# A change to a kernel

A Trainium2 kernel in Tile. Each change is traced through the code before it is run; then its result is given, and at the end why.

## The kernel

This version passes the check below. Parts that the changes do not touch are left out, as marked.

~~~python
from collections import deque
from contextlib import ExitStack
import numpy as np
import concourse.bass as bass
import concourse.tile as tile
from concourse import mybir
from concourse.masks import make_identity
from concourse._compat import with_exitstack
F32 = mybir.dt.float32
BF16 = mybir.dt.bfloat16
I32 = mybir.dt.int32
AF = mybir.ActivationFunctionType
ALU = mybir.AluOpType
AX = mybir.AxisListType
PSUM = bass.MemoryType.PSUM
P = 128
IB = 512
TB = IB // P
WB = 2 * IB
OWN, OWN4 = 704, 576
LN_EPS = 1e-5
ALPHA = 0.2
E_MAX = 60.0
GAP = 64.0
@with_exitstack
def adj_resnorm_d4(ctx: ExitStack, tc: tile.TileContext, x_in, xT_in, adj, adjT, w0g, w0gT, a0, w1a, b1a,
                   w1b, b1b, w2, w2T, att_src, att_dst, b2, w3s, w3n, out):
    nc = tc.nc
    N, F = x_in.shape
    NT = N // P
    NB = N // IB
    NW = N // WB
    HID = w1a.shape[2]
    HH = HID // P
    H = att_src.shape[1]
    FO = F // H
    const = ctx.enter_context(tc.tile_pool(name="const", bufs=1))
    state = ctx.enter_context(tc.tile_pool(name="state", bufs=1))
    small = ctx.enter_context(tc.tile_pool(name="small", bufs=3))
    def load_const(src, shape, name):
        t = const.tile(shape, F32, name=name)
        nc.scalar.dma_start(t, src)
        return t
    x = state.tile([P, NT, F], F32, name="x")
    xT = state.tile([P, N], F32, name="xT")
# ... lines 46 to 50 left out
    B1A, B1B, W2 = [const.tile(shape, F32, name=name) for name, shape in (("B1A", [P, HH]), ("B1B", [P, 1]), ("W2", [P, F]))]
    ATS, ATD, B2R = [const.tile(shape, F32, name=name) for name, shape in (("ATS", [P, 1]), ("ATD", [P, 1]), ("B2R", [P, F]))]
    W2S = const.tile([P, F + H], F32, name="W2S")
    W3 = const.tile([P, 2, F], F32, name="W3")
    ident = const.tile([P, P], F32, name="ident")
    make_identity(nc, ident)
    eps = const.tile([P, 1], F32, name="eps")
    nc.vector.memset(eps, LN_EPS)
    ones = const.tile([P, 1], F32, name="ones")
    nc.vector.memset(ones, 1.0)
    rdeg = const.tile([P, NT], F32, name="rdeg")
    mv = const.tile([P, NT, 2], F32, name="mv")
    es = const.tile([P, NT, H], F32, name="es")
    cs = const.tile([P, NT, H], F32, name="cs")
    deg = const.tile([P, NT, NW + 1], F32, name="deg")
    flag = const.tile([1, 1], I32, name="flag")
    WD = const.tile([P, 96], F32, name="WD")
    selD = const.tile([96, H, P], BF16, name="selD")
    def later_inputs():
        for t, src in ((B1A, b1a), (B1B, b1b), (W2, w2), (ATS, att_src.rearrange("o h f -> (h f) o")),
                       (ATD, att_dst.rearrange("o h f -> (h f) o")), (B2R, b2.to_broadcast([P, F])), (W2S[:, 0:F], w2T),
                       (W3[:, 0, :], w3n), (W3[:, 1, :], w3s)):
            tc.keep_in_program_order(nc.sync.dma_start(t, src))
    def later_constants(psum, name):
        with tc.tile_pool(name="setup", bufs=1) as pool:
            att = pool.tile([P, 2, H], F32, name="att")
            nc.vector.memset(att, 0.0)
            for h in range(H):
                hp = slice(h * FO, (h + 1) * FO)
                for s, v in enumerate((ATS, ATD)):
                    tc.keep_in_program_order(nc.vector.tensor_copy(att[hp, s, h:h + 1], v[hp, :]))
            nc.vector.memset(WD, 0.0)
            pw = psum.tile([P, 2, H], F32, name=name)
            nc.tensor.matmul(pw, W2, att.rearrange("p s h -> p (s h)"), start=True, stop=True)
            nc.vector.tensor_copy(W2S[:, F:F + H], pw[:, 0, :])
            for part in range(3):
                nc.vector.tensor_copy(WD[:, 32 * part:32 * part + H], pw[:, 1, :])
            rows = pool.tile([96, H], F32, name="rows")
            nc.vector.tensor_reduce(rows, ident[0:96, :].rearrange("p (q c) -> p c q", q=4)[:, 0:H, 0:3], AX.X, ALU.add)
            nc.vector.tensor_copy(selD, rows[:, :, None].to_broadcast([96, H, P]))
            tc.keep_in_program_order(nc.vector.tensor_tensor(W3[:, 1, :], W3[:, 1, :], ident, ALU.add))
            mean = pool.tile([P, P], F32, name="mean")
            nc.vector.memset(mean, 1.0 / F)
            pw = psum.tile([P, 2 * F], F32, name=name)
            nc.tensor.matmul(pw, mean, W3.rearrange("p s f -> p (s f)"), start=True, stop=True)
            nc.vector.tensor_sub(W3.rearrange("p s f -> p (s f)"), W3.rearrange("p s f -> p (s f)"), pw)
    def chunk(pool, src, ib, c, name="chunk"):
        t = pool.tile([P, TB, IB], F32, name=name)
        nc.sync.dma_start(t, src[ib, c])
        return t
    def transpose4(pool, name, src):
        p = pool.tile([P, TB, P], F32, name=name)
        for k in range(TB):
            nc.tensor.transpose(p[:, k, :], src(k), ident)
        return p
    def stats(r, t):
        st = small.tile([P, 6], F32, name="st")
        nc.vector.bn_stats(st, r)
        nc.vector.bn_aggr(mv[:, t, :], st)
    def normalize(r, ts):
        s = small.tile([P, len(ts)], F32, name="rstd")
        nc.scalar.activation(s, mv[:, ts[0]:ts[-1] + 1, 1], AF.Sqrt, bias=eps)
        nc.vector.reciprocal(s, s)
        for k, t in enumerate(ts):
            nc.vector.tensor_scalar(r[:, k, :], r[:, k, :], mv[:, t, 0:1], s[:, k:k + 1],
                                    op0=ALU.subtract, op1=ALU.mult)
    def normalize_x(g, pool, name):
        normalize(x[:, g * TB:(g + 1) * TB, :], range(g * TB, (g + 1) * TB))
        p = transpose4(pool, name, lambda k: x[:, g * TB + k, :])
        nc.scalar.copy(xT[:, g * IB:(g + 1) * IB], p.rearrange("p k i -> p (k i)"))
    def layer0_general(ps_acc, ps_tr, ps_mm):
        nc.scalar.dma_start(xT, xT_in)
        nc.scalar.dma_start(x, x_in.rearrange("(t p) f -> p t f", p=P))
        with tc.tile_pool(name="g0", bufs=1) as l0:
            hw = state.tile([P, NT, F], F32, name="hw", tag="v")
            ep = l0.tile([P, N], F32, name="ep")
            em = l0.tile([P, N], F32, name="em")
            with tc.tile_pool(name="g0a", bufs=2) as l0a, tc.tile_pool(name="g0ld", bufs=4) as ld:
                u = l0a.tile([P, NT, 2], F32, name="u", bufs=1)
                for g in range(NB):
                    blk = slice(g * IB, (g + 1) * IB)
                    pT = ps_acc.tile([P, IB], F32, name="pacc")
                    nc.tensor.matmul(pT, W0, xT[:, blk], start=True, stop=True)
                    hwT = l0a.tile([P, IB], F32, name="hwT")
                    nc.scalar.copy(hwT, pT)
                    pn = ps_mm.tile([P, TB, F], F32, name="pmm")
                    for k in range(TB):
                        nc.tensor.matmul(pn[:, k, :], xT[:, g * IB + k * P:g * IB + (k + 1) * P], W0,
                                         start=True, stop=True)
                    nc.vector.tensor_copy(hw[:, g * TB:(g + 1) * TB, :], pn)
                    pu = ps_tr.tile([P, TB, 2], F32, name="ptr")
                    for k in range(TB):
                        nc.tensor.matmul(pu[:, k, :], hwT[:, k * P:(k + 1) * P], A0, start=True, stop=True)
                    nc.vector.tensor_copy(u[:, g * TB:(g + 1) * TB, :], pu)
                up = l0a.tile([P, NT, 2, 3], BF16, name="up", bufs=1)
                un = l0a.tile([P, NT, 2, 3], BF16, name="un", bufs=1)
# ... lines 147 to 152 left out
                sel = l0a.tile([6, 2, P], F32, name="sel", bufs=1)
                nc.vector.memset(sel, 0.0)
                nc.vector.memset(sel[0:3, 0, :], 1.0)
                nc.vector.tensor_scalar(sel[:, 1, :], sel[:, 0, :], -1.0, 1.0, op0=ALU.mult, op1=ALU.add)
                for ib in range(NB):
                    pe = ps_acc.tile([6, IB], F32, name="pacc")
                    for c in range(NB):
                        a = chunk(ld, adjT, ib, c)
                        pos = l0a.tile([P, TB, IB], BF16, name="pos")
                        neg = l0a.tile([P, TB, IB], BF16, name="neg")
                        nc.vector.tensor_scalar(pos, a, 0.0, None, op0=ALU.is_gt)
                        nc.vector.tensor_scalar(neg, a, 0.0, None, op0=ALU.is_lt)
                        for k in range(TB):
                            jt = c * TB + k
                            nc.tensor.matmul(pe, up[:, jt].rearrange("p s t -> p (s t)"), pos[:, k, :],
                                             start=jt == 0, stop=False)
                            nc.tensor.matmul(pe, un[:, jt].rearrange("p s t -> p (s t)"), neg[:, k, :],
                                             start=False, stop=jt == NT - 1)
                    parts = l0a.tile([6, IB], F32, name="parts")
                    nc.scalar.copy(parts, pe)
                    for s, e in ((0, ep), (1, em)):
                        pb = ps_mm.tile([P, IB], F32, name="pmm")
                        nc.tensor.matmul(pb, sel[:, s, :], parts, start=True, stop=True)
                        blk = e[:, ib * IB:(ib + 1) * IB]
                        nc.scalar.copy(blk, pb)
                        nc.vector.scalar_tensor_tensor(blk, blk, ALPHA, blk, op0=ALU.mult, op1=ALU.max)
                lo = l0a.tile([P, 2], F32, name="lo", bufs=1)
                nc.vector.tensor_reduce(lo[:, 0:1], ep, AX.X, ALU.min)
                nc.vector.tensor_reduce(lo[:, 1:2], em, AX.X, ALU.min)
                nc.vector.tensor_tensor(lo[:, 0:1], lo[:, 0:1], lo[:, 1:2], ALU.min)
                for e in (ep, em):
                    nc.vector.tensor_scalar(e, e, lo[:, 0:1], GAP, op0=ALU.subtract, op1=ALU.add)
            with tc.tile_pool(name="g0r", bufs=2) as l0r:
                for t in range(NT):
                    a = l0r.tile([P, N], F32, name="arow")
                    nc.sync.dma_start(a.rearrange("p (w i) -> p w i", w=NW), adj[:, t // 2, :, t % 2, :].rearrange("w p i -> p w i"))
                    s = l0r.tile([P, N], F32, name="s")
                    m = small.tile([P, 1], F32, name="m")
                    mq = small.tile([P, 4], F32, name="mq")
                    nc.vector.scalar_tensor_tensor(s, a, 0.0, ep, op0=ALU.is_gt, op1=ALU.mult)
                    for h in range(4):
                        q = slice(h * N // 4, (h + 1) * N // 4)
                        sn = l0r.tile([P, N // 4], F32, name="sn")
                        nc.vector.scalar_tensor_tensor(sn, a[:, q], 0.0, em[:, q], op0=ALU.is_lt, op1=ALU.mult)
                        nc.vector.tensor_tensor_reduce(s[:, q], s[:, q], sn, 1.0, 0.0, ALU.add, ALU.max,
                                                       accum_out=mq[:, h:h + 1])
                    nc.vector.tensor_reduce(m, mq, AX.X, ALU.max)
                    nc.vector.tensor_scalar_mul(m, m, -1.0)
                    z = small.tile([P, 1], F32, name="zr")
# ... lines 202 to 204 left out
                    gT = l0r.tile([P, NT, P], F32, name="gT", bufs=1)
                    po = ps_acc.tile([P, F], F32, name="pacc")
# ... lines 207 to 209 left out
                    for jt in range(NT):
                        nc.tensor.matmul(po, gT[:, jt, :], hw[:, jt, :], start=jt == 0, stop=jt == NT - 1)
                    nc.vector.scalar_tensor_tensor(x[:, t, :], po, z, x[:, t, :], op0=ALU.mult, op1=ALU.add)
                    stats(x[:, t, :], t)
            for g in range(NB):
                normalize_x(g, ps_tr, "ptr")
    def layer0(ld, ps_acc, ps_tr, ps_mm):
        with tc.tile_pool(name="l0", bufs=1) as l0, tc.tile_pool(name="l0w", bufs=2) as l0w, \
                tc.tile_pool(name="l0k", bufs=3) as l0k, \
                tc.tile_pool(name="ps_den", bufs=2, space=PSUM) as ps_den:
            hw = state.tile([P, NT, F], F32, name="hw", tag="v")
            numT = state.tile([P, N], F32, name="numT", tag="yn")
            edges = xT
            u = l0.tile([P, NT, 2], F32, name="u")
            both = l0.tile([P, NT, 32], BF16, name="both")
            xp = l0.tile([P, NT, 32], BF16, name="xp")
            e = l0.tile([P, NT], F32, name="e")
            xe = l0.tile([P, NT], F32, name="xe")
            den = l0.tile([P, NT], F32, name="den")
            bad = l0.tile([P, NB * NB + 2], F32, name="bad")
            sel = l0.tile([P, 2], F32, name="sel")
            nc.vector.memset(both, 0.0)
            nc.vector.memset(xp, 0.0)
            for col in range(2):
                nc.vector.tensor_reduce(sel[:, col:col + 1],
                                        ident.rearrange("p (q c) -> p q c", q=4)[:, :, 3 * col:3 * col + 3],
                                        AX.XY, ALU.add)
            def split3(dst, col, v):
                for part in range(3):
                    nc.vector.tensor_copy(dst[:, :, col + part], v)
                    if part < 2:
                        nc.vector.tensor_sub(v, v, dst[:, :, col + part])
            def masks(a, pinned=False):
                pos = l0w.tile([P, TB, IB], BF16, name="pos", bufs=5)
                r = nc.vector.tensor_scalar(pos, a, 0.0, None, op0=ALU.is_gt)
                if pinned:
                    tc.keep_in_program_order(r)
                return pos
            nought = l0.tile([P, P], BF16, name="nought")
            nc.vector.memset(nought, 0.0)
            def keep_busy(moving, n):
                idle = ps_tr.tile([P, IB], F32, name="ptr")
                for k in range(n):
                    nc.tensor.matmul(idle, nought, moving(k), start=True, stop=True)
            keep_busy(lambda k: xp.rearrange("p t c -> p (t c)")[:, 0:IB], 28)
            WA = l0.tile([P, F + 4], F32, name="WA")
            nc.vector.memset(WA[:, F + 2:F + 4], 0.0)
            pw = ps_mm.tile([P, 2], F32, name="pmm")
            nc.tensor.matmul(pw, W0T, A0, start=True, stop=True)
            nc.vector.tensor_copy(WA[:, 0:F], W0)
            nc.vector.tensor_copy(WA[:, F:F + 2], pw)
            begun = []
            for g in range(NB):
                for half in range(2):
                    two = slice(g * TB + 2 * half, g * TB + 2 * half + 2)
                    pn = ps_mm.tile([P, 2, F + 4], F32, name="pmm")
                    for k in range(2):
                        t = g * TB + 2 * half + k
                        nc.tensor.matmul(pn[:, k, :], xT[:, t * P:(t + 1) * P], WA, start=True, stop=True)
                    nc.vector.tensor_copy(u[:, two, :], pn[:, :, F:F + 2])
                    nc.vector.tensor_copy(hw[:, two, :], pn[:, :, 0:F])
                if g % 2:
                    a = chunk(ld, adjT, 0, 3 + g // 2)
                    begun.append((a, masks(a, True)))
                if g % 4 == 3:
                    half = slice((g - 3) * TB, (g + 1) * TB)
                    split3(both[:, half, :], 0, u[:, half, 0])
            def count_bad(a, n):
                junk = l0w.tile([P, TB, IB], mybir.dt.float8e4, name="junk", bufs=1)
                nc.scalar.activation(junk, a, AF.Relu, scale=-1.0, accum_out=bad[:, n:n + 1], saturate=False)
            ordered = []
            def in_order(r):
                if ordered:
                    if ordered[-1] is not None:
                        tc.add_manual_dep(r.ins, ordered[-1].ins.name, mybir.DependencyInfo(
                            mybir.DependencyClass.NoSync, mybir.DependencyReason.DATA), reason="in_order")
                    ordered.append(r)
            def edge_sums(pe, pos, j, wgt, first, last):
                for k in range(TB):
                    in_order(nc.tensor.matmul(pe[32 * k:32 * k + 32, :], wgt[:, j * TB + k, :], pos[:, k, :],
                                              start=first, stop=last))
            def columns(parts):
                pc = ps_tr.tile([P, TB, 2], F32, name="ptr")
                for k in range(TB):
                    nc.tensor.matmul(pc[:, k, :], parts[:, k * P:(k + 1) * P], sel, start=True, stop=True)
                return pc
            def product(p, j, a, first, last):
                for k in range(TB):
                    in_order(nc.tensor.matmul(p, hw[:, j * TB + k, :], a[:, k, :], start=first and k == 0,
                                              stop=last and k == TB - 1))
            def diagonal_sums(i, p, pe, a, pos):
                edge_sums(pe, pos, i, xp, True, True)
                nc.scalar.copy(edges[:, i * IB:(i + 1) * IB], pe)
            def diagonal_product(i, p, pe, a, pos):
                product(p, i, a, i == 0, True)
                nc.scalar.copy(numT[:, i * IB:(i + 1) * IB], p)
            def add(i, p, pe):
                for acc, part in ((numT, p), (edges, pe)):
                    blk = acc[:, i * IB:(i + 1) * IB]
                    nc.vector.tensor_add(blk, part, blk)
            def above_sums(i, kept):
                pe = ps_mm.tile([P, IB], F32, name="pmm")
                for n, (j, a) in enumerate(kept):
                    edge_sums(pe, masks(a), j, xp, n == 0, n == len(kept) - 1)
                blk = edges[:, i * IB:(i + 1) * IB]
                nc.vector.tensor_add(blk, pe, blk)
            def above_products(i, kept):
                p = ps_acc.tile([P, IB], F32, name="pacc")
                for n, (j, a) in enumerate(kept):
                    product(p, j, a, n == 0, n == len(kept) - 1)
                blk = numT[:, i * IB:(i + 1) * IB]
                nc.vector.tensor_add(blk, p, blk)
            def scores(i, pe):
                tb = slice(i * TB, (i + 1) * TB)
                parts = l0w.tile([P, IB], F32, name="parts", bufs=1)
                (nc.vector.tensor_copy if i < 4 else nc.scalar.copy)(parts, pe)
                sums = columns(parts)
                nc.vector.tensor_copy(e[:, tb], sums[:, :, 0])
                nc.vector.tensor_copy(den[:, tb], sums[:, :, 1])
                nc.vector.scalar_tensor_tensor(e[:, tb], e[:, tb], ALPHA, e[:, tb], op0=ALU.mult, op1=ALU.max)
                nc.vector.tensor_scalar(xe[:, tb], e[:, tb], -E_MAX, E_MAX, op0=ALU.max, op1=ALU.min)
                nc.scalar.activation(xe[:, tb], xe[:, tb], AF.Exp)
                nc.vector.tensor_mul(hw[:, tb, :], hw[:, tb, :], xe[:, tb][:, :, None].to_broadcast([P, TB, F]))
                split3(xp[:, tb, :], 3, xe[:, tb])
                nc.vector.tensor_copy(both[:, tb, 3:6], xp[:, tb, 3:6])
            rest = None
            kept = {}
            for i in range(3):
                p = None
                pe = ps_den.tile([P, IB], F32, name="pden")
                order = [*range(i + 3, NB), *range(i - 1), i + 1, i + 2, *range(max(i - 1, 0), i + 1)]
                kept[i], known = [], []
                for n, j in enumerate(order):
# ... lines 343 to 355 left out
                    count_bad(a, i * NB + n)
                    if n == 1 and rest:
                        diagonal_product(*rest)
                        diagonal_sums(*rest)
                    if n == 2 and i == 2:
                        above_sums(0, kept[0][:1])
                        above_products(0, kept[0][:1])
                    if j <= i and p is None and n > 0:
                        p = ps_acc.tile([P, IB], F32, name="pacc")
                    if j < i:
                        known.append((j, a))
                    while n > 0 and known:
                        j, a = known.pop(0)
                        product(p, j, a, j == 0, False)
                scores(i, pe)
                rest = (i, p, pe, own, pos)
            kept[0] = kept[0][1:]
            waiting = []
            ordered.append(None)
            for i in range(3, NB):
                if i == 4:
# ... lines 377 to 379 left out
                pe = ps_den.tile([P, IB], F32, name="pden")
                p = None
                def sums_of(i, j, pe, first, last, pool=None, name="chunk"):
                    a = chunk(pool or ld, adjT, i, j, name)
                    pos = masks(a)
                    edge_sums(pe, pos, j, both, first, last)
                    count_bad(a, i * NB + j)
                    return j, a, pos
                last_sums = i == NB - 1
                groups = [first[:2], first[2:4], [*first[4:], i - 1, i]]
                if len(groups[2]) > 3:
                    groups = [first[:3], first[3:5], [*first[5:], i - 1, i]]
                for g, group in enumerate(groups):
                    if g == 0 and waiting:
                        for n, j in enumerate(waiting):
                            kept[i - 1].append(sums_of(i - 1, j, rest[2], False, n == len(waiting) - 1, l0k, f"keep{j - i + 1}")[:2])
                        scores(i - 1, rest[2])
                    got = [sums_of(i, j, pe, j == first[0], last_sums and j == i) for j in group]
                    if g == 1:
                        diagonal_sums(*rest)
                        above_sums(i - 3, kept[i - 3])
                        diagonal_product(*rest)
                    if g == 0:
                        p = ps_acc.tile([P, IB], F32, name="pacc")
                    for n, (j, a, pos) in enumerate(got):
                        if j < i:
                            product(p, j, a, j == 0, False)
                        if g == 1 and n == 0:
                            above_products(i - 3, kept.pop(i - 3))
                    if g == 2:
                        rest = (i, p, pe, got[-1][1], got[-1][2])
                waiting = list(range(i + 1, min(i + 3, NB)))
                if i == 5:
                    later_inputs()
                if i == 7:
                    later_constants(ps_mm, "pmm")
            scores(NB - 1, rest[2])
            last = NB * NB
            nc.vector.tensor_reduce(bad[:, last:last + 1], e, AX.X, ALU.max)
            nc.vector.tensor_scalar(bad[:, last:last + 1], bad[:, last:last + 1], E_MAX, None, op0=ALU.is_gt)
            nc.vector.tensor_reduce(bad[:, last + 1:last + 2], e, AX.X, ALU.min)
            nc.vector.tensor_scalar(bad[:, last + 1:last + 2], bad[:, last + 1:last + 2], -E_MAX, None, op0=ALU.is_lt)
            def finish(i):
                tb = slice(i * TB, (i + 1) * TB)
                nc.vector.tensor_add(den[:, tb], columns(edges[:, i * IB:(i + 1) * IB])[:, :, 1], den[:, tb])
                z = small.tile([P, TB], F32, name="z")
                nc.vector.tensor_scalar_max(z, den[:, tb], 1e-27)
                nc.vector.reciprocal(z, z)
                nc.vector.scalar_tensor_tensor(z, den[:, tb], 0.0, z, op0=ALU.is_gt, op1=ALU.mult)
                q = transpose4(ps_tr, "ptr", lambda k: numT[:, (i * TB + k) * P:(i * TB + k + 1) * P])
                for k in range(TB):
                    t = i * TB + k
                    nc.vector.scalar_tensor_tensor(x[:, t, :], q[:, k, :], z[:, k:k + 1], x[:, t, :],
                                                   op0=ALU.mult, op1=ALU.add)
                    stats(x[:, t, :], t)
                normalize_x(i, ps_tr, "ptr")
# ... lines 436 to 438 left out
            for g in range(0, len(again), 3):
                got = []
                for i, j in again[g:g + 3]:
                    a = chunk(ld, adjT, i, j)
                    if j == i + 3:
                        rows[i] = ps_den.tile([P, IB], F32, name="pden"), None
                    edge_sums(rows[i][0], masks(a), j, xp, j == i + 3, j == NB - 1)
                    got.append((i, j, a))
                if g == 3:
                    diagonal_sums(*rest)
                if g in (6, 9):
                    above_sums(NB - 5 + g // 3, kept[NB - 5 + g // 3])
                for i, j, a in got:
                    if j == i + 3:
                        rows[i] = rows[i][0], ps_acc.tile([P, IB], F32, name="pacc")
                    product(rows[i][1], j, a, j == i + 3, j == NB - 1)
                    if j == NB - 1:
                        add(i, rows[i][1], rows[i][0])
                        todo.append(i)
                    elif todo:
                        finished.append(todo.pop(0))
                        finish(finished[-1])
                if g == 3:
                    diagonal_product(*rest)
                    todo.append(NB - 1)
                if g in (6, 9):
                    above_products(NB - 5 + g // 3, kept[NB - 5 + g // 3])
                    todo.append(NB - 5 + g // 3)
            for i in todo:
                finish(i)
                finished.append(i)
            total = small.tile([P, 2], F32, name="total")
            nc.vector.tensor_reduce(total[:, 0:1], bad, AX.X, ALU.add)
            nc.vector.tensor_scalar(total[:, 1:2], total[:, 0:1], 0.0, None, op0=ALU.not_equal)
            pb = ps_mm.tile([1, 2], F32, name="pmm")
            nc.tensor.matmul(pb, ones, total, start=True, stop=True)
            nc.vector.tensor_copy(flag, pb[:, 1:2])
        return finished
    def network(usual):
        with ExitStack() as whole:
            enter = lambda **kw: whole.enter_context(tc.tile_pool(reuse_waits="tile", **kw))
            with ExitStack() as first, ExitStack() as l1h_pool:
                ps_acc, ps_tr, ps_mm = [first.enter_context(tc.tile_pool(name=n, bufs=2, space=PSUM, reuse_waits="tile"))
                                        for n in ("ps_acc", "ps_tr", "ps_mm")]
# ... lines 483 to 488 left out
                dv = state.tile([96, N], BF16, name="dv")
                l1w = l1h_pool.enter_context(tc.tile_pool(name="l1w", bufs=2, reuse_waits="tile"))
                l1h = l1h_pool.enter_context(tc.tile_pool(name="l1h", bufs=1, reuse_waits="tile"))
                W1A = l1h.tile([P, 3, HID], F32, name="W1A")
                nc.scalar.dma_start(W1A, w1a.rearrange("k p f -> p k f"))
                W1B = l1h.tile([P, 3 * HH, F], F32, name="W1B")
                nc.scalar.dma_start(W1B, w1b.rearrange("k (h p) f -> p (k h) f", p=P))
                def elu(dst, p, bias):
                    r = l1w.tile([P, IB], F32, name="elu_r")
                    n = l1w.tile([P, IB], F32, name="elu_n")
                    nc.scalar.activation(r, p, AF.Relu, bias=bias)
                    nc.vector.tensor_scalar(n, p, bias, 0.0, op0=ALU.add, op1=ALU.min)
                    nc.scalar.activation(n, n, AF.Exp)
                    nc.vector.scalar_tensor_tensor(dst, n, -1.0, r, op0=ALU.add, op1=ALU.add)
                def propagate(stationary, order=range(NB), beside=None):
                    for ib in range(NB):
                        p = ps_acc.tile([P, IB], F32, name="pacc")
                        for n, c in enumerate(order):
                            a = chunk(ld, adjT, ib, c)
                            for k in range(TB):
                                nc.tensor.matmul(p, stationary(c * TB + k), a[:, k, :], start=n == 0 and k == 0,
                                                 stop=n == NB - 1 and k == TB - 1)
                            if beside and n == 0:
                                beside(p, ib)
                        yield ib, slice(ib * IB, (ib + 1) * IB), p
                t1 = state.tile([P, NT, F], F32, name="t1", tag="yn")
                t1T = l1h.tile([P, N], F32, name="t1T")
                hT = l1h.tile([P, HH, N], F32, name="hT")
                wd = l1h.tile([P, HH, F], F32, name="wd")
                nc.vector.tensor_sub(wd, W1B[:, 0:HH, :], W1B[:, 2 * HH:3 * HH, :])
                w2x = l1h.tile([P, HH, F], F32, name="w2x")
# ... lines 520 to 524 left out
                v = state.tile([P, NT, F], F32, name="v")
                for ib, blk, p in propagate(lambda jt: t1[:, jt, :]):
                    t2T = l1w.tile([P, IB], F32, name="t2T")
                    nc.vector.scalar_tensor_tensor(t2T, p, 2.0, xT[:, blk], op0=ALU.mult, op1=ALU.subtract)
                    for hh in range(HH):
                        ph = ps_mm.tile([P, IB], F32, name="pmm")
                        for k, r in enumerate((xT[:, blk], t1T[:, blk], t2T)):
                            nc.tensor.matmul(ph, W1A[:, k, hh * P:(hh + 1) * P], r, start=k == 0, stop=k == 2)
                        elu(hT[:, hh, blk], ph, B1A[:, hh:hh + 1])
                    q = ps_tr.tile([P, TB, F], F32, name="ptr")
                    for k in range(TB):
                        for hh in range(HH):
                            nc.tensor.matmul(q[:, k, :], hT[:, hh, (ib * TB + k) * P:(ib * TB + k + 1) * P],
                                             w2x[:, hh, :], start=hh == 0, stop=hh == HH - 1)
                    nc.vector.tensor_copy(v[:, ib * TB:(ib + 1) * TB, :], q)
                w = state.tile([P, NT, F], F32, name="w", tag="yn")
                h0T = xT
                def times_w1(p, ib):
                    for hh in range(HH):
                        nc.tensor.matmul(p, W1B[:, HH + hh, :], hT[:, hh, ib * IB:(ib + 1) * IB], start=False, stop=False)
                for ib, blk, p in propagate(lambda jt: v[:, jt, :], beside=times_w1):
                    lvT = l1w.tile([P, IB], F32, name="t2T")
# ... lines 547 to 549 left out
                    ph = ps_mm.tile([P, IB], F32, name="pmm")
                    for hh in range(HH):
                        nc.tensor.matmul(ph, wd[:, hh, :], hT[:, hh, blk], start=hh == 0, stop=hh == HH - 1)
                    nc.scalar.copy(h0T[:, blk], ph)
            ps_nd = enter(name="ps_nd", bufs=1, space=PSUM)
# ... lines 555 to 557 left out
            hc = state.tile([P, NT, H, FO], F32, name="hc", tag="v")
            y = xT.rearrange("p (t f) -> p t f", f=F)
            first_sums = ExitStack()
            ps_first = first_sums.enter_context(tc.tile_pool(name="ps_first", bufs=1, space=PSUM, reuse_waits="tile"))
            l2w = enter(name="l2w", bufs=1)
            def block_end(ib, p):
                blk = slice(ib * IB, (ib + 1) * IB)
                tb = slice(ib * TB, (ib + 1) * TB)
                oT = l2w.tile([P, IB], F32, name="oT", tag="z")
                rn = l2w.tile([P, 2, IB], F32, name="rn", tag="nd")
                r, n = rn[:, 0, :], rn[:, 1, :]
                nc.vector.tensor_add(oT, p, h0T[:, blk])
                nc.vector.tensor_scalar(n, oT, B1B, 0.0, op0=ALU.add, op1=ALU.min)
                nc.scalar.activation(n, n, AF.Exp)
                nc.scalar.activation(r, oT, AF.Relu, bias=B1B)
# ... lines 573 to 579 left out
                s = small.tile([P, TB], F32, name="rstd")
                m = small.tile([P, TB], F32, name="mean")
# ... lines 582 to 591 left out
                nc.scalar.activation(m[:, 0:1], m[:, 0:1], AF.Exp, scale=0.0)
                nc.gpsimd.tensor_tensor(x[:, tb, :], x[:, tb, :], B2R[:, None, :].to_broadcast([P, TB, F]), ALU.add)
                for half in range(2):
                    two = slice(ib * TB + 2 * half, ib * TB + 2 * half + 2)
                    pn = ps_x.tile([P, 2, F + H], F32, name="px")
                    for k in range(2):
                        t = ib * TB + 2 * half + k
                        nc.tensor.matmul(pn[:, k, :], xT[:, t * P:(t + 1) * P], W2S, start=True, stop=True)
                    yield
                    nc.scalar.activation(cs[:, two, :], pn[:, :, F:F + H], AF.Exp, scale=0.2)
                    nc.scalar.activation(es[:, two, :], pn[:, :, F:F + H], AF.Exp, scale=0.8)
                    for k in range(2):
                        t = ib * TB + 2 * half + k
                        nc.vector.tensor_mul(hc[:, t], pn[:, k, 0:F].rearrange("p (h f) -> p h f", f=FO),
                                             cs[:, t, :][:, :, None].to_broadcast([P, H, FO]))
                ended.append(ib)
            def block_targets(ib):
                blk = slice(ib * IB, (ib + 1) * IB)
                pd = ps_x.tile([96, IB], F32, name="px")
                nc.tensor.matmul(pd, WD, xT[:, blk], start=True, stop=True)
                yield
                nc.scalar.activation(pd, pd, AF.Exp, scale=-0.8)
# ... lines 614 to 620 left out
            def weights(nt, head, den):
                return cs[:, nt, head:head + 1].to_broadcast([P, FO]) if den else hc[:, nt, head, :]
            class Pass:
                def __init__(self, blocks, heads):
                    self.blocks, self.heads = blocks, heads
                    self.parts = [(h, b) for h in heads for b in blocks]
                    self.wide = len(blocks) == 2
                    self.mp, self.half = blocks[0] // 2, blocks[0] % 2
                    self.D, self.made = None, 0
                    self.sums = ps_nd
                def load(self, nt):
                    if self.wide:
                        if nt % 2 == 0:
                            self.a2 = ld.tile([P, 2, WB], F32, name="chunk")
                            nc.sync.dma_start(self.a2, adj[self.mp, nt // 2])
                        a = self.a2[:, nt % 2, :]
                        ap = ps_a[nt % len(ps_a)].tile([P, WB], F32, name="a")
                    else:
                        if nt % 4 == 0:
                            self.a2 = ld.tile([P, 2, WB], F32, name="chunk").rearrange("p r (t i) -> p r t i", t=2)
                            for r in range(2):
                                nc.sync.dma_start(self.a2[:, r], adj[self.mp, nt // 2 + r, :, :, self.half * IB:(self.half + 1) * IB])
                        if nt % 2 == 0:
                            self.ap2 = ps_a[nt // 2 % 2].tile([P, WB], F32, name="a").rearrange("p (t i) -> p t i", t=2)
# ... lines 645 to 651 left out
                def targets(self, parts=range(4)):
                    if self.D is None:
                        self.D = l2w.tile([P, 4, IB], F32, name="D", bufs=2)
                    size = 2 if self is passes[2] else 1
                    for some in (parts[i:i + size] for i in range(0, len(parts), size)):
                        ds = []
                        for q, (pool, name) in zip(some, ((ps_x, "px"), (ps_p, "pp"))):
                            head, block = self.parts[q]
                            ds.append(pool.tile([P, IB], F32, name=name))
                            nc.tensor.matmul(ds[-1], selD[:, head, :], dv[:, block * IB:(block + 1) * IB], start=True, stop=True)
                        yield
                        for q, d in zip(some, ds):
                            nc.scalar.copy(self.D[:, q, :], d)
                            self.made += 1
                def step(self, nt, a, ap):
                    assert self.made == 4
                    tau = l2w.tile([P, 4, IB], F32, name="tau", bufs=4)
                    tau2 = l2w.tile([P, 4, IB], F32, name="tau2", bufs=4)
                    n = 2 if self.wide else 1
                    flat = lambda t: t.rearrange("p q i -> p (q i)")
                    for q in range(0, 4, n):
                        head = self.parts[q][0]
                        nc.vector.scalar_tensor_tensor(flat(tau[:, q:q + n]), flat(self.D[:, q:q + n]),
                                                       es[:, nt, head:head + 1], ap, op0=ALU.max, op1=ALU.mult)
                    if self.wide:
                        t, t2 = flat(tau), flat(tau2)
# ... lines 678 to 681 left out
                    else:
                        own = OWN4 // 2
                        rep = lambda v, q: v[:, None, :].to_broadcast([P, q, v.shape[1]])
                        nc.vector.tensor_tensor(tau2[:, 0:2, 0:own], tau[:, 0:2, 0:own], rep(ap[:, 0:own], 2), ALU.mult)
                        nc.gpsimd.tensor_tensor(tau2[:, 0:2, own:IB], tau[:, 0:2, own:IB], rep(a[:, own:IB], 2), ALU.mult)
                        nc.gpsimd.tensor_tensor(tau2[:, 2:4, :], tau[:, 2:4, :], rep(a, 2), ALU.mult)
                    return tau, tau2
                def product(self, is_den, nt, r):
                    if nt == 0 and is_den:
                        self.den = self.sums.tile([P, IB], F32, name="den")
                    elif nt == 0:
                        self.num = self.sums.tile([P, IB], F32, name="num")
                    acc = self.den if is_den else self.num
                    for q, (head, _) in enumerate(self.parts):
                        nc.tensor.matmul(acc[32 * q:32 * q + 32, :], weights(nt, head, is_den), r[:, q, :],
                                         start=nt == 0, stop=nt == NT - 1)
                    if nt == NT - 1:
                        if is_den:
                            self.nd = (acc3[:, 0:WB].rearrange("p (q i) -> p q i", q=2) if self is passes[1]
                                       else l2w.tile([P, 2, IB], F32, name="nd"))
                        nc.scalar.copy(self.nd[:, int(is_den), :], acc)
                def finish(self):
                    more = (ps_p, "pp") if self in passes[0:2] else (ps_nd, "den") if self is passes[-1] else None
                    turn = lambda pool, name, i: transpose4(pool, name, lambda k: self.nd[:, i, k * P:(k + 1) * P])
                    q = turn(ps_x, "px", 1)
                    if more:
                        qn = turn(*more, 0)
                    yield
                    rd = small.tile([P, TB, 4], F32, name="rd")
                    nc.vector.reciprocal(rd, q.rearrange("p k (g f) -> p k g f", f=FO)[:, :, :, 0])
                    if not more:
                        qn = turn(ps_x, "px", 0)
                        yield
                    z = l2w.tile([P, TB, 4, FO], F32, name="z")
                    nc.vector.tensor_mul(z.rearrange("p k q f -> p (k q) f"), qn.rearrange("p k (g f) -> p (k g) f", f=FO),
                                         rd.rearrange("p k g -> p (k g)")[:, :, None].to_broadcast([P, TB * 4, FO]))
                    n, f = len(self.blocks), slice(self.heads[0] * FO, (self.heads[-1] + 1) * FO)
                    for i, b in enumerate(self.blocks):
                        xb = x[:, b * TB:(b + 1) * TB, f].rearrange("p k (h f) -> p k h f", f=FO)
                        eng = nc.vector if self is passes[-1] else nc.gpsimd
                        eng.tensor_tensor(xb, z.rearrange("p k (h b) f -> p k h b f", b=n)[:, :, :, i, :], xb, ALU.add)
                    yield
            def layer3_blocks(blocks):
                yield
                s = small.tile([P, 2 * TB], F32, name="rstd2")
                for j, b in enumerate(blocks):
                    q = transpose4(ps_x, "px", lambda k: x[:, b * TB + k, :])
                    yield
                    xb = l2w.tile([P, TB, P], F32, name="xb", tag="z")
# ... lines 731 to 738 left out
                    for half in range(2):
                        pool, name = ((ps_nd, "den") if final else (ps_p, "pp") if blocks[0] == 0 else (ps_x, "px"))
                        q = (pool if half else ps_x).tile([P, 2, 2, F], F32, name=name if half else "px")
                        for k in range(2):
                            nc.tensor.matmul(q[:, k].rearrange("p s f -> p (s f)"), xb[:, 2 * half + k, :],
                                             W3.rearrange("p s f -> p (s f)"), start=True, stop=True)
                        qs.append((half, q))
                        if half == 0 and (final or blocks[0] == 0):
# ... lines 747 to 757 left out
            def layer3_product(blocks):
                first, last = blocks[0] == 0, blocks[-1] == NB - 1
                done = None
                for ib in range(NB):
                    parts = 2 if last and ib == NB - 1 else 1
                    n = IB // parts
                    for lo in range(0, IB, n):
                        blk = slice(ib * IB + lo, ib * IB + lo + n)
                        p = (ps_nd.tile([P, n], F32, name="num") if last and (ib + lo // n) % 2 else
                             ps_p.tile([P, n], F32, name="pp"))
                        for c in blocks:
                            if lo == 0:
                                a = chunk(ld, adjT, ib, c)
                            for k in range(TB):
                                end = c == blocks[-1] and k == TB - 1
                                nc.tensor.matmul(p, y[:, c * TB + k, :], a[:, k, lo:lo + n], start=c == blocks[0] and k == 0,
                                                 stop=end)
                                if done and k == 1:
                                    layer3_out(done)
                                    done = None
                                yield end
                        if first:
                            nc.scalar.copy(acc3[:, blk], p)
                        else:
                            nc.vector.tensor_add(acc3[:, blk], p, acc3[:, blk])
                        if last:
                            done = range((ib * IB + lo) // P, (ib * IB + lo + n) // P)
                        yield True
                if done:
                    layer3_out(done)
            def layer3_out(ts):
                q = ps_x.tile([P, len(ts), P], F32, name="px")
                o = l2w.tile([P, len(ts), F], F32, name="o", tag="tau", bufs=4)
                for k, t in enumerate(ts):
                    nc.tensor.transpose(q[:, k, :], acc3[:, t * P:(t + 1) * P], ident)
                for k, t in enumerate(ts):
                    nc.vector.scalar_tensor_tensor(o[:, k, :], q[:, k, :], rdeg[:, t:t + 1], x[:, t, :],
                                                   op0=ALU.mult, op1=ALU.add)
                    stats(o[:, k, :], t)
                s = small.tile([P, len(ts)], F32, name="rstd")
                m = small.tile([P, len(ts)], F32, name="mean")
# ... lines 799 to 809 left out
            acc3 = state.tile([P, N], F32, name="acc3", tag="yn")
            with tc.manual_schedule(engines={mybir.EngineType.PE, mybir.EngineType.DVE, mybir.EngineType.Activation,
# ... lines 812 to 821 left out
                todo += [(p, nt) for p in passes[2:] for nt in range(NT)]
                ahead = None
                def one(queue):
                    while queue:
                        r = next(queue[0], None)
                        if r is not None or queue[0].gi_frame is not None:
                            return r
                        queue.popleft()
                    return True
                def start_product(blocks):
                    pieces.append(layer3_product(blocks))
                    return
                    yield
                def load():
                    nonlocal ahead
                    if todo and todo[0][0] is not passes[1]:
                        ahead = todo[0][0].load(todo[0][1])
                def step():
                    this, nt = todo.popleft()
                    assert nt // TB in ended
                    tau, tau2 = this.step(nt, *ahead)
                    behind.append((this, nt, tau, tau2))
                    if nt == NT - 1 and this is passes[0]:
                        chains.append(passes[2].targets())
# ... lines 846 to 860 left out
                def products():
                    if len(behind) > 2:
                        this, nt, _, tau2 = behind.popleft()
                        num(this, nt, tau2)
                    this, nt, tau, tau2 = behind.popleft()
                    this.product(True, nt, tau)
                    num(this, nt, tau2)
                    this, nt, tau, _ = behind[0]
                    this.product(True, nt, tau)
                for ib in range(NB):
                    early = ib == 1
                    p = ps_nd.tile([P, IB], F32, name="num") if early else ps_p.tile([P, IB], F32, name="pp")
# ... lines 873 to 938 left out
def kernel(x, adj, L0_gnn_W, L0_gnn_a, L1_gnn_W0, L1_gnn_b0, L1_gnn_W1, L1_gnn_b1, L2_gnn_weight,
# ... lines 940 to 943 left out
    def blocks(v, rows, cols):
        return v.reshape(v.shape[0] // rows, rows // P, P, v.shape[1] // cols, cols).transpose(3, 0, 2, 1, 4)
# ... lines 946 to 955 left out
    for name, value in host.items():
        v = np.ascontiguousarray(value)
        arrays[f"in_{name}"] = v
        args.append(nc.dram_tensor(f"in_{name}", v.shape, mybir.dt.from_np(v.dtype), kind="ExternalInput").ap())
    args.append(nc.dram_tensor("out_0", x.shape, mybir.dt.from_np(x.dtype), kind="ExternalOutput").ap())
# ... lines 961 to 965 left out
~~~

## The check

Each version is built for the chip and then run in the instruction-level simulator with its race detector on. The run must end, and the outputs must be finite and agree with the reference within bounds. A version can fail by a data race, a semaphore race, a deadlock, NaN or inf, wrong values, a read of memory that it has not written, or a refusal by the build. The simulator fills memory that was never written with NaN and refuses most reads of bytes that still belong to an earlier tile. Tile gives a tile its slot at its first write; tiles of one tag take their slots in the order in which the code first writes them, while other ready work may be reordered; a deadlock over slots is found when the kernel is built.

## Change 1, to the kernel above

~~~diff
--- before.py
+++ after.py
@@ -291,7 +291,7 @@
             def columns(parts):
                 pc = ps_tr.tile([P, TB, 2], F32, name="ptr")
                 for k in range(TB):
-                    nc.tensor.matmul(pc[:, k, :], parts[:, k * P:(k + 1) * P], sel, start=True, stop=True)
+                    in_order(nc.tensor.matmul(pc[:, k, :], parts[:, k * P:(k + 1) * P], sel, start=True, stop=True))
                 return pc
             def product(p, j, a, first, last):
                 for k in range(TB):
@@ -393,7 +393,6 @@
                     if g == 0 and waiting:
                         for n, j in enumerate(waiting):
                             kept[i - 1].append(sums_of(i - 1, j, rest[2], False, n == len(waiting) - 1, l0k, f"keep{j - i + 1}")[:2])
-                        scores(i - 1, rest[2])
                     got = [sums_of(i, j, pe, j == first[0], last_sums and j == i) for j in group]
                     if g == 1:
                         diagonal_sums(*rest)
@@ -404,6 +403,8 @@
                     for n, (j, a, pos) in enumerate(got):
                         if j < i:
                             product(p, j, a, j == 0, False)
+                        if g == 0 and n == 0 and waiting:
+                            scores(i - 1, rest[2])
                         if g == 1 and n == 0:
                             above_products(i - 3, kept.pop(i - 3))
                     if g == 2:
@@ -413,7 +414,6 @@
                     later_inputs()
                 if i == 7:
                     later_constants(ps_mm, "pmm")
-            scores(NB - 1, rest[2])
             last = NB * NB
             nc.vector.tensor_reduce(bad[:, last:last + 1], e, AX.X, ALU.max)
             nc.vector.tensor_scalar(bad[:, last:last + 1], bad[:, last:last + 1], E_MAX, None, op0=ALU.is_gt)
@@ -452,6 +452,8 @@
                     if j == i + 3:
                         rows[i] = rows[i][0], ps_acc.tile([P, IB], F32, name="pacc")
                     product(rows[i][1], j, a, j == i + 3, j == NB - 1)
+                    if j == 3:
+                        scores(NB - 1, rest[2])
                     if j == NB - 1:
                         add(i, rows[i][1], rows[i][0])
                         todo.append(i)
~~~

### Trace

1. The hunks in order.
 - `columns`: its four matmuls into the `ptr` PSUM tile go through `in_order`, which adds NoSync edges on the PE queue.
 - Row loop, g == 0: `scores(i - 1, rest[2])` leaves the place before `got`.
 - Row loop, product part: the same call now stands after the first possible product of group 0, guarded by `waiting`.
 - After the row loop: `scores(NB - 1, rest[2])` is removed from before the reductions of `e`.
 - Loop over `again`: `scores(NB - 1, rest[2])` is called after the product of a pair with `j == 3`.
 Buffers touched by the moved calls: `parts` (one slot), `sel`, `ptr`, `e`, `den`, `xe`, `hw`, `xp`, `both`, and the `pden` tile in `rest[2]`.

2. Row count. The uses `kept[NB - 5 + g // 3]` at g of 6 and 9, and `if i == 7: later_constants`, fit NB = 8, so NT = 32 and row i owns columns 4i to 4i+3 of `e`. The conclusions below need only that the last row is NB - 1.

3. Can the new PE edges in `columns` form a cycle? `in_order` does nothing until `ordered.append(None)`, so rows 0 to 2 are unchanged. At i = 4, the chain is the `both` sums of row 3 for 4 and 5, the sums of group 0, a product, then `columns`. Its input `parts` is copied from `rest[2]`, whose sums stand earlier in that chain. Each added edge points back in program order. `ptr` has two slots; a `columns` tile made in `scores` is freed by two vector copies that need nothing later on PE. No cycle shows here.

4. Does group 0 of row i need what `scores(i - 1)` writes? That call scales `hw[:, tb, :]` and writes `xp` and `both[:, tb, 3:6]` for block i-1. The groups are `first[:2], first[2:4], [*first[4:], i - 1, i]`, or the three-wide form; i-1 is named in group 2. The lines defining `first` are left out. If it holds only other blocks, as the separate i-1 suggests, the sums and products of group 0 read earlier blocks, and block i-1 is first needed in group 2 and in `diagonal_sums(*rest)` at g == 1, both later. Nothing printed contradicts this.

5. Does each of rows 3 to 6 still get its scores? At i = 3, `waiting` is empty and row 2 was scored in the first loop. At i = 4, `waiting` is [4, 5], so row 3 is scored; at i = 5, row 4; at i = 7, `waiting` is [7], so row 6. Group 0 is non-empty, so n == 0 occurs once. `rest` still names row i-1 there, because it is replaced only at g == 2. These moves lose no call.

6. Who writes `e` for row 7 before its first read? The only printed writes are in `scores`: `nc.vector.tensor_copy(e[:, tb], sums[:, :, 0])` and the operation on the same slice after it. There is no memset of `e = l0.tile([P, NT], F32, name="e")`. After the row loop, blocks 0 to 6 are written: columns 0 to 27. The removed line wrote columns 28 to 31.

7. The next lines now run first: `nc.vector.tensor_reduce(bad[:, last:last + 1], e, AX.X, ALU.max)` and the ALU.min twin. Both read all 32 columns. Could scheduling put the later write ahead of them? Dependencies follow the order in which the code gives the accesses, so the later `scores` is a write after these reads and must wait for them. The reads therefore meet columns 28 to 31 of a tile that has its slot from row 0 but was never written there, on all 128 partitions, in every schedule.

8. Could those bytes hold something harmless? `e` has one slot and is allocated once in `layer0`, with no earlier write under that name. The bytes are either NaN fill or an earlier tile's remains, and either is an illegal read. The `is_gt` that follows might hide a NaN in `bad`, but does not undo the read.

9. The `again` loop. Lines 436 to 438, which build it, are left out; if `j >= i + 3` there, j == 3 occurs only for i = 0, one call. Whether block 7 of `xp` is ready in time depends on that order and stays open. `rest[2]` is read before `diagonal_sums(*rest)` only if that pair comes no later than the g == 3 group. All this comes after the read in step 7.

10. Forecast: the queue edges and the row 3 to 6 moves show no fault, and no build obstacle appears. The certain fault is the two reductions over `e` before the last row's four columns have been written; the first failure should be a read of unwritten memory, with NaN only its consequence.

Verdict before the run: it reads memory that it has not written, or goes out of bounds (chance of passing: 4 in 100).

### Result

The version read memory that it had not written, or went out of bounds.

~~~text
RuntimeError: Attempt to read data for sbuf tensor e_134 (id: 35) accessed memory that's partially uninitialized
~~~

## Trying a fix

Steps 6 and 7 found it: `e_134` is the tile `e`, partly uninitialized because its last block is unscored when reduced. The reductions must follow scoring. Scoring must also precede every `again` read of block NB - 1, which `j == 3` does not secure if row 0 is not first.

~~~diff
--- before.py
+++ after.py
@@ -416,8 +416,4 @@
                     later_constants(ps_mm, "pmm")
             last = NB * NB
-            nc.vector.tensor_reduce(bad[:, last:last + 1], e, AX.X, ALU.max)
-            nc.vector.tensor_scalar(bad[:, last:last + 1], bad[:, last:last + 1], E_MAX, None, op0=ALU.is_gt)
-            nc.vector.tensor_reduce(bad[:, last + 1:last + 2], e, AX.X, ALU.min)
-            nc.vector.tensor_scalar(bad[:, last + 1:last + 2], bad[:, last + 1:last + 2], -E_MAX, None, op0=ALU.is_lt)
             def finish(i):
                 tb = slice(i * TB, (i + 1) * TB)
@@ -444,4 +440,6 @@
                         rows[i] = ps_den.tile([P, IB], F32, name="pden"), None
                     edge_sums(rows[i][0], masks(a), j, xp, j == i + 3, j == NB - 1)
+                    if g == 0 and not got:
+                        scores(NB - 1, rest[2])
                     got.append((i, j, a))
                 if g == 3:
@@ -453,6 +451,4 @@
                         rows[i] = rows[i][0], ps_acc.tile([P, IB], F32, name="pacc")
                     product(rows[i][1], j, a, j == i + 3, j == NB - 1)
-                    if j == 3:
-                        scores(NB - 1, rest[2])
                     if j == NB - 1:
                         add(i, rows[i][1], rows[i][0])
@@ -470,4 +466,8 @@
                 finish(i)
                 finished.append(i)
+            nc.vector.tensor_reduce(bad[:, last:last + 1], e, AX.X, ALU.max)
+            nc.vector.tensor_scalar(bad[:, last:last + 1], bad[:, last:last + 1], E_MAX, None, op0=ALU.is_gt)
+            nc.vector.tensor_reduce(bad[:, last + 1:last + 2], e, AX.X, ALU.min)
+            nc.vector.tensor_scalar(bad[:, last + 1:last + 2], bad[:, last + 1:last + 2], -E_MAX, None, op0=ALU.is_lt)
             total = small.tile([P, 2], F32, name="total")
             nc.vector.tensor_reduce(total[:, 0:1], bad, AX.X, ALU.add)
~~~

Every block of `e` is now written before the reductions, which still precede `total`. Scoring stays deferred behind the first `again` edge sums, but precedes the remaining sums, all products there and `diagonal_sums(*rest)`. Where scoring now stands, the two `pden` slots hold the first row and `rest[2]`. The left-out order remains a risk: a first pair with j = NB - 1 would read `xp` too early. Chance of passing: 87 in 100.

The patched version passed the check.

The pass confirms the order in which `e` is filled and then reduced. The patch cures the fault, though it was not run on a chip. It gives up part of the change: the last scoring now stands before the first product of `again`. That second move rests on a guess at the left-out order of `again`; its need is not proven.

## Why change 1 failed

The rule comes from Tile's tracking of accesses: a read depends on the writes that the code gives before it, and a write given later waits for that read. In the kernel above, `scores(NB - 1, rest[2])` stood directly before `last = NB * NB`, so all blocks were written when the whole-tile reductions came.

On a chip (not run) the failing version would reduce stale bytes into `bad`, then `total` and `flag`, and the true last-block scores would escape the test. The flag could be wrong either way; what then follows from it is left out.

The trace in hindsight. The forecast before the change was run was right; steps 6 and 7 decided it. The condition that step 9 sets for `rest[2]` is needed but not enough: in the g == 3 group `diagonal_sums(*rest)` stands before the loop that calls `scores`, so the pair with `j == 3` must come before that group, among the first three pairs of `again`, for `rest[2]` to be read first.

NB = 8 in step 2 is inferred from uses, as the shape is not printed. Steps 4 and 9 rest on left-out lines, those that define `first` and `again`. The patched version keeps the edges in `columns` and the moved calls in the row loop, so its pass settles for the simulator the doubts of steps 3 and 4. It no longer uses the `j == 3` place, so it leaves the doubt of step 9 about that place open.

To carry over. When a call that writes one slice of a tile is moved later, list every read between its old and new place that touches the slice, reads of the whole tile included; under Tile such a read is ordered before the late write and meets the slice unwritten, or with its older values if something else wrote it before.
